# A change to a kernel

A Trainium2 kernel in Tile. Each change is traced through the code before it is run; then its result is given, and at the end why.

## The inputs

The reference program's inputs, by name, type and shape:

~~~text
x: float32 [16, 128, 256]
ctx_2048: float32 [16, 128, 256]
mask_1x1x2048x2048_if1: int32 [1, 1, 256, 256]
L0_attn_w_q: float32 [256, 256]
L0_attn_w_k: float32 [256, 256]
L0_attn_w_v: float32 [256, 256]
L0_attn_w_o: float32 [256, 256]
L0_xattn_wq: float32 [128, 128]
L0_xattn_bq: float32 [128]
L0_xattn_wk: float32 [128, 128]
L0_xattn_bk: float32 [128]
L0_xattn_wv: float32 [128, 128]
L0_xattn_bv: float32 [128]
L0_xattn_wo: float32 [128, 128]
L0_xattn_bo: float32 [128]
L0_ffn_W1: float32 [8, 256, 512]
L0_ffn_b1: float32 [8, 512]
L0_ffn_W2: float32 [8, 512, 512]
L0_ffn_b2: float32 [8, 512]
L0_ffn_W3: float32 [8, 512, 256]
L0_ffn_b3: float32 [8, 256]
L0_ffn_Wg: float32 [256, 8]
L0_ffn_bg: float32 [8]
L1_attn_W_q: float32 [256, 256]
L1_attn_Wd_kv: float32 [64, 256]
L1_attn_W_uv: float32 [256, 64]
L1_attn_W_uk: float32 [256, 64]
L1_attn_W_o: float32 [256, 256]
L1_attn_gamma: float32 [64]
L1_attn_beta: float32 [64]
L1_ffn_W_q: float32 [256, 128]
L1_ffn_keys: float32 [2, 64, 64]
L1_ffn_down_embed: float32 [512, 256]
L1_ffn_up_embed: float32 [512, 256]
L1_ffn_gate_w: float32 [256, 1024]
L1_ffn_up_w: float32 [256, 1024]
L1_ffn_down_w: float32 [1024, 256]
~~~

## The kernel

This version passes the check below. Parts that the changes do not touch are left out, as marked.

~~~python
import math
from contextlib import ExitStack
import concourse.bass as bass
import concourse.tile as tile
from concourse import mybir
from concourse.masks import make_causal_mask, make_identity
from concourse._compat import with_exitstack
F32 = mybir.dt.float32
BF16 = mybir.dt.bfloat16
I32 = mybir.dt.int32
U32 = mybir.dt.uint32
AF = mybir.ActivationFunctionType
ALU = mybir.AluOpType
AX = mybir.AxisListType
PSUM = bass.MemoryType.PSUM
P = 128
# ... lines 17 to 22 left out
CAPS = (672, 640, 592, 560, 536, 512, 492, 476)
CAP = CAPS[0]
@with_exitstack
def kernel_body(ctx: ExitStack, tc: tile.TileContext, a: dict, out: bass.AP):
    nc = tc.nc
    B = a["x"].shape[0]
    NT = B * P
    HALF = NT // 2
    const = ctx.enter_context(tc.tile_pool(name="const", bufs=1))
    xpool = ctx.enter_context(tc.tile_pool(name="xpool", bufs=1))
    wp = ctx.enter_context(tc.tile_pool(name="weights", bufs=1))
    small = ctx.enter_context(tc.tile_pool(name="small", bufs=4))
# ... lines 35 to 39 left out
    x_t.append(load(xpool, [P, D], a["x"][0], "x_0"))
# ... lines 41 to 54 left out
    for b in range(1, B):
        x_t.append(load(xpool, [P, D], a["x"][b], f"x_{b}"))
    def head_columns(pool, keys, heads, name, count=4):
        hd = 32 * 4 * (2 if keys == 1 else 1) // heads
        per = 32 // hd
        tiles = []
        for n in range(count):
            t = pool.tile([P, heads // per * keys, per * (32 + hd)], F32, name=f"{name}_{n}")
            nc.gpsimd.memset(t, 0.0)
            tiles.append(t)
        return tiles
    def value_and_one_columns(pool, name, count):
        tiles = []
        for n in range(count):
# ... lines 69 to 72 left out
            tiles.append(t)
        return tiles
    def max_columns(pool, name):
        tiles = []
        for n in range(2):
            t = pool.tile([P, 2, P], BF16, name=f"{name}_{n}")
            nc.gpsimd.memset(t, 0.0)
            tiles.append(t)
# ... lines 81 to 97 left out
        nc.gpsimd.memset(ones16[:, i, i * 16 : (i + 1) * 16], 1.0)
    v16 = head_columns(cpool, 1, 16, "v16")
    nmx = max_columns(cpool, "nmx")
    pick = const.tile([P, 4, P], BF16, name="pick")
    nc.vector.tensor_copy(pick, hm[:, 6:10].unsqueeze(2).to_broadcast([P, 4, P]))
    above = const.tile([P, P], BF16, name="above")
    nc.gpsimd.memset(above, 1.0)
    nc.gpsimd.affine_select(
        above, above, pattern=[[1, P]], compare_op=ALU.is_gt, fill=0.0, base=0, channel_multiplier=-1
    )
    onesb = const.tile([P, P], BF16, name="onesb")
    nc.gpsimd.memset(onesb, 1.0)
    v8 = value_and_one_columns(w0, "v8", 2)
    iota8 = const.tile([P, 8], F32, name="iota8")
    nc.gpsimd.iota(iota8, [[1, 8]], base=0, channel_multiplier=0, allow_small_or_imprecise_dtypes=True)
    gv = const.tile([P, B, 8], F32, name="gv")
    oh = const.tile([P, B, 2, 8], F32, name="oh")
    place = const.tile([P, B, 2], U32, name="place")
    free = [const.tile([P, 8], F32, name=f"free_{n}") for n in range(2)]
    nc.gpsimd.memset(free[0], 0.0)
    xs = tc.dram_tile([8 * CAP + 8 * NT, D], F32, name="xs")
    ys = tc.dram_tile([sum(CAPS), D], F32, name="ys")
    zero = w0.tile([P, D], F32, name="zero")
    nc.gpsimd.memset(zero, 0.0)
    xw = load(cpool, [P, 6, P], a["xw"], "xw", eng=nc.gpsimd)
    xb = load(cpool, [P, 4], a["xb"], "xb", eng=nc.gpsimd)
    bv2 = load(cpool, [P, D], a["bv2"].partition_broadcast(P), "bv2", eng=nc.gpsimd)
    rope = load(cpool, [P, 2, D], a["rope"], "rope", eng=nc.gpsimd)
# ... lines 126 to 135 stand in the diff
        return w1, w2, w3, b12, b3
    w1q = load(cpool, [P, 2, D], a["l1_wqT"].rearrange("(c p) o -> p c o", p=P), "w1q", eng=nc.gpsimd)
    w1uk = load(cpool, [P, 2, 64], a["l1_wuk"].rearrange("(c p) l -> p c l", p=P), "w1uk", eng=nc.gpsimd)
    w1d = load(cpool, [P, 2, 64], a["l1_wdT"].rearrange("(c p) l -> p c l", p=P), "w1d", eng=nc.gpsimd)
    w1uv = load(cpool, [64, D], a["l1_wuvT"], "w1uv", eng=nc.gpsimd)
    w1o = load(cpool, [P, 2, D], a["l1_woT"].rearrange("(c p) o -> p c o", p=P), "w1o", eng=nc.gpsimd)
    gb = load(wp, [64, 2], a["gb"], "gb", eng=nc.gpsimd)
    fq = load(wp, [P, 2, P], a["f_wq"].rearrange("(c p) o -> p c o", p=P), "fq", eng=nc.gpsimd)
    fkeys = wp.tile([P, 2, 64], F32, name="fkeys")
    for hf in range(2):
        nc.gpsimd.dma_start(fkeys[hf * 64 : (hf + 1) * 64], a["f_keys"].rearrange("t d k -> d t k"))
    for n in range(8 * CAP // P):
        nc.sync.dma_start(xs[n * P : (n + 1) * P, :], zero)
    ordered = [False]
    class Written:
        def __init__(self, engine):
            self.engine = engine
        def __getattr__(self, name):
            def issue(*args, **kw):
                instruction = getattr(self.engine, name)(*args, **kw)
                if ordered[0]:
                    tc.keep_in_program_order(instruction)
                return instruction
            return issue
    vec, act, pool = Written(nc.vector), Written(nc.scalar), Written(nc.gpsimd)
    def statistics(src):
        st = small.tile([P, 6], F32, name="st")
        mv = small.tile([P, 2], F32, name="mv")
        ve = small.tile([P, 1], F32, name="ve")
        rstd = small.tile([P, 1], F32, name="rstd")
# ... lines 166 to 176 left out
    def evacuate(dst, src):
# ... lines 178 to 180 left out
        else:
            nc.scalar.copy(dst, src)
    def mm(*args, **kw):
        tc.keep_in_program_order(nc.tensor.matmul(*args, **kw))
    def turned(out, src, identity):
        tc.keep_in_program_order(nc.tensor.transpose(out, src, identity))
    class InTurn:
        def __init__(self, *pools):
            self.pools, self.n = pools, 0
        def tile(self, *args, **kw):
            self.n += 1
            return self.pools[self.n % len(self.pools)].tile(*args, **kw)
# ... lines 193 to 195 left out
        def tile(self, shape, dtype, name):
            self.n += 1
            half = self.bank[:, self.n % 2, :]
            if dtype == BF16:
                half = half.bitcast(BF16)
            half = half[0 : shape[0], 0 : math.prod(shape[1:])]
            return half if len(shape) == 2 else half.rearrange("p (a b) -> p a b", a=shape[1])
    def attention_tiles(st, ahead):
        scores = st.enter_context(tc.tile_pool(name="ps_st", bufs=2, space=PSUM))
        sums = st.enter_context(tc.tile_pool(name="ps_o", bufs=1, space=PSUM))
        extra = st.enter_context(ExitStack())
        pl = dict(st=scores, o=sums, m=extra.enter_context(tc.tile_pool(name="ps_m", bufs=3, space=PSUM)))
        def switch():
            extra.close()
            pl["st"] = InTurn(scores, scores, extra.enter_context(tc.tile_pool(name="ps_st2", bufs=1, space=PSUM)))
            last = extra.enter_context(tc.tile_pool(name="ps_m2", bufs=1, space=PSUM))
            pl["m"] = Halves(last.tile([P, 2, D], F32, name="ps_half"))
# ... lines 213 to 215 left out
    def by_beats(blocks, switch=None, at=None):
        begin, beats = 0, {}
        for H, lag, score, jobs, order in blocks:
            for i, b in enumerate(order):
                for h in range(H):
                    n = begin + H * i + h
                    beats.setdefault(n, [[], [], []])[0].append((score["beat"], (b, h), 0))
                    beats.setdefault(n + lag, [[], [], []])[0].append((score["beat"], (b, h), 1))
                    beats.setdefault(n + lag + 2, [[], [], []])[1].append((score["sums"], b, h))
                for k, (off, job) in enumerate(jobs):
                    if callable(off):
                        off = off(i)
                    beats.setdefault(begin + H * i + off, [[], [], []])[2].append((begin, k, i, job, b))
            begin += H * len(order)
        for n in sorted(beats):
            if n == at:
                switch()
            scores, sums, jobs = beats[n]
# ... lines 234 to 238 left out
            for _, _, _, job, b in sorted(jobs, key=lambda j: j[:3]):
# ... lines 240 to 242 left out
    def maxima_parts(pl, nm, parts, per):
        at = parts.rearrange("p c (g n) -> p c g n", g=4)
        rest = nm
        for t in range(3):
            part = at[:, :, :, 4 * t : 4 * t + per]
            vec.tensor_copy(part, rest)
            if t < 2:
                left = pl["w"].tile([P, 2, 4, per], F32, name=f"left{t}")
                vec.tensor_tensor(left, rest, part, ALU.subtract)
                rest = left
    def turned_maxima(pl, parts):
        pt = pl["m"].tile([P, 2, P], BF16, name="ps_m")
# ... lines 255 to 257 left out
        act.copy(nmT, pt)
# ... lines 259 to 266 left out
    def sums_out(pl, o):
        out = pl["w"].tile([P, 2, D], F32, name="ol")
        act.copy(out, o)
# ... lines 270 to 277 left out
    def rows_of(g):
        return slice(32 * g, 32 * g + 32)
    def causal_scores(pl, kept, scale=1.0):
        def beat(s, t):
# ... lines 282 to 289 left out
            for on, dst, mask in ((t, t and pt, causT), (s, s and ps, caus)):
                if on:
                    for g in range(2):
                        mm(
# ... lines 294 to 296 left out
            if t:
                for i in range(2):
                    for g in range(2):
                        mm(
# ... lines 301 to 303 left out
            for c in range(2):
                if t:
                    for g in range(2):
                        mm(
# ... lines 308 to 310 left out
                if s:
                    for i in range(2):
                        for g in range(2):
                            mm(
# ... lines 315 to 321 left out
            if t:
                pT = pl["p"].tile([P, 2, 2, 2, P], F32, name="pT")
                act.activation(pT, pt, AF.Exp, scale=scale)
                zt.setdefault("pT", []).append(pT)
        def sums(b, i):
# ... lines 327 to 330 left out
            for c in range(2):
                for g in range(4):
                    mm(
# ... lines 334 to 336 left out
            for g in range(4):
                mm(
# ... lines 339 to 341 left out
        return dict(beat=beat, sums=sums)
    def cross_scores(pl, heads, kept, lag):
        per = heads // 4
        def beat(s, t):
# ... lines 346 to 355 left out
            if t:
                for n in range(2):
                    for g in range(2):
                        mm(
# ... lines 360 to 362 left out
                for g in range(2):
                    mm(
# ... lines 365 to 367 left out
            if s:
                for n in range(2):
                    for g in range(2):
                        mm(
# ... lines 372 to 382 left out
        def sums(b, u):
# ... lines 384 to 389 left out
            first, last = u == 0, u == heads // 2 - 1
            if per == 4:
                for g in range(4):
                    mm(
                        o[rows_of(g), i, :], lhsT=z["v"][:, 4 * kc + g, 2 * i + n, :], rhs=pTs[g // 2][:, g % 2, n, :],
                        start=first, stop=last,
                    )
                return
            for g in range(4):
                mm(
# ... lines 400 to 402 left out
            for g in range(4):
                mm(
                    o[rows_of(g), 1, :], lhsT=ones16[:, 2 * i + n, :], rhs=pTs[g // 2][:, g % 2, n, :],
                    start=False, stop=last,
                )
        return dict(beat=beat, sums=sums)
    def attention_pools(st):
        return dict(
# ... lines 411 to 413 left out
            m=st.enter_context(tc.tile_pool(name="ps_m", bufs=2, space=PSUM)),
# ... lines 415 to 418 left out
    def transposed_pair(pl, dst, src):
        ps = pl["m"].tile([P, 2, P], F32, name="ps_m")
# ... lines 421 to 423 left out
    def padded(pool, heads, name):
        tiles = []
        for n in range(2):
            t = pool.tile([P, 2, (heads + 1) * P], F32, name=f"{name}_{n}")
            nc.gpsimd.memset(t, 0.0)
            tiles.append(t)
# ... lines 430 to 441 left out
    def cross_heads(pl, heads, q, k, v, masked=None):
        hd = P // heads
        per = 32 // hd
# ... lines 445 to 448 left out
        for j in range(per):
            for g in range(4):
                h = g * per + j
                rows = slice(32 * g, 32 * g + 32)
# ... lines 453 to 456 left out
                for qc in range(2):
                    nc.tensor.matmul(
                        ps[:, qc, :], lhsT=q[rows, qc * P : (qc + 1) * P], rhs=k[j][rows, :], start=True, stop=True
# ... lines 460 to 479 left out
                last = j == per - 1 and g == 3 and masked is None
                for kc in range(2):
                    nc.tensor.matmul(
                        o, lhsT=v[:, kc, h * P : (h + 1) * P], rhs=pT[:, kc].rearrange("p c q -> p (c q)"),
                        start=first, stop=(last and kc == 1),
# ... lines 485 to 487 left out
        if masked is not None:
            us = pl["m"].tile([P, 2, P], F32, name="ps_m")
# ... lines 490 to 524 left out
    ps = pprep.tile([P, 4], F32, name="ps_prep")
    nc.tensor.matmul(ps, lhsT=ones, rhs=asum, start=True, stop=True)
# ... lines 527 to 569 left out
    def ternary(pl):
        def quantised(src, tag):
            am = small.tile([P, 1], F32, name="am")
            vec.tensor_reduce(am, src, AX.X, ALU.max, apply_absolute_value=True)
            isx = small.tile([P, 1], F32, name=f"isx_{tag}")
            vec.tensor_scalar(isx, am, EPS, 1.0 / 127.0, ALU.max, ALU.mult)
            sx = small.tile([P, 1], F32, name="sx")
# ... lines 577 to 582 left out
        def turned_integers(qb, tag):
            tp = pl["m"].tile([P, 2, P], BF16, name="ps_m")
# ... lines 585 to 587 left out
            act.copy(qT, tp)
            return qT
        kept = {}
        def tail(last, others):
            return lambda i: last if i >= B - 2 else others
        def quantise(b):
# ... lines 594 to 596 left out
            sv = small.tile([P, 1], F32, name="sv")
            vec.tensor_mul(sv, isx, wmean[:, 2:3])
            kept[b] = qb, diag, sv
        def step(b):
            qb, diag, sv = kept[b]
            xqT = turned_integers(qb, "x")
            ps = pl["m"].tile([P, P], F32, name="ps_m")
            mm(ps, lhsT=ones, rhs=diag, start=True, stop=True)
            row = pl["w"].tile([P, P], F32, name="isx_row")
            act.copy(row, ps)
            kept[b] = xqT, row, sv
        def project(b):
            xqT, row, sv = kept[b]
            pss = [pl["m"].tile([P, 2, D], F32, name="ps_m") for _ in range(2)]
            for i in range(3):
                for oc in range(2):
                    for c in range(2):
                        mm(
# ... lines 615 to 617 left out
            for c in range(2):
                mm(pss[1][:, 1, :], lhsT=xqT[:, c, :], rhs=wqkv[:, c, 3, :], start=(c == 0), stop=(c == 1))
# ... lines 620 to 636 left out
        def turn(b):
            ot = pl["m"].tile([P, 2, P], F32, name="ps_m")
# ... lines 639 to 641 left out
        def out_integers(b):
            qb, iso = kept[b]
            so = small.tile([P, 1], F32, name="so")
            vec.tensor_scalar_mul(so, iso, wmean[:, 3:4])
            kept[b] = turned_integers(qb, "o"), so
        def finish(b):
            oqT, so = kept.pop(b)
            po = pl["m"].tile([P, D], F32, name="ps_m")
            for c in range(2):
                mm(po, lhsT=oqT[:, c, :], rhs=wout[:, c, :], start=(c == 0), stop=(c == 1))
# ... lines 652 to 657 left out
        jobs = [(1, parts), (2, maxima), (6, divide), (-3, step), (tail(14, 9), finish), (tail(8, 7), turn),
                (tail(11, 8), out_integers), (-2, project), (tail(15, 10), scale_rows), (-4, quantise)]
        return 2, 3, causal_scores(pl, kept, qk_scale), jobs, range(B)
# ... lines 661 to 663 left out
        act.activation(t, ps, AF.Identity, bias=xb[:, n : n + 1])
        return t
    def rotated(pl, plain, n, dst):
        t1 = pl["w"].tile([P, D], F32, name="rot_t")
        vec.stream_shuffle(t1, plain, mates)
        t0 = pl[dst].tile([P, D], F32, name=f"rot{n}")
        vec.tensor_tensor(t0, plain, rope[:, 0, :], ALU.mult)
        pool.tensor_tensor(t1, t1, rope[:, 1, :], ALU.mult)
        pool.tensor_tensor(t0, t0, t1, ALU.add)
        return t0
    gates = {}
    together = [list(range(n, min(n + 2, B))) if n < B - 4 else [n] for n in range(0, B - 4, 2)] + [[n] for n in range(max(B - 4, 0), B)]
    group_of = {b: g for g in together for b in g}
    def gate_turn(pl, b):
        pt = pl["m"].tile([P, 2, P], F32, name="ps_m")
        for c in range(2):
            turned(pt[:, c, :], x_t[b][:, c * P : (c + 1) * P], ident)
        group = group_of[b]
        if b == group[0]:
            gates[b] = pl["w"].tile([P, 2, 2, P], F32, name="gate_xT", bufs=2)
        act.copy(gates[group[0]][:, b - group[0]], pt)
    def gate(pl, b):
        group = group_of[b]
        if b != group[-1]:
            return
        N = len(group)
        pools = {1: pl["w"], 2: small}
        xT = gates[group[0]]
        pg = pl["m"].tile([P, N, 8], F32, name="ps_m")
# ... lines 693 to 698 stand in the diff
        vec.tensor_reduce(gm, gw, AX.X, ALU.max, negate=True)
        gs = pools[N].tile([P, N], F32, name=f"gs{N}")
        for k in range(N):
            act.activation(gw[:, k, :], gw[:, k, :], AF.Exp, bias=gm[:, k : k + 1], accum_out=gs[:, k : k + 1])
        gates[group[0]] = gw, gs
    def gate_best(pl, b):
        group = group_of[b]
        if b != group[-1]:
            return
        N = len(group)
        pools = {1: pl["w"], 2: small}
        gw, gs = gates[group[0]]
        vec.reciprocal(gs, gs)
        vec.tensor_tensor(gw, gw, gs.unsqueeze(2).to_broadcast([P, N, 8]), ALU.mult)
        gi = pools[N].tile([P, N, 8], U32, name=f"gi{N}")
        for k in range(N):
            vec.max(gv[:, group[k], :], gw[:, k, :])
            vec.max_index(gi[:, k, :], gv[:, group[k], :], gw[:, k, :])
        gates[group[0]] = gi
    def gate_rows(pl, b):
        group = group_of[b]
        if b != group[-1]:
            return
        N = len(group)
        pools = {1: pl["w"], 2: small}
        span = slice(group[0], group[-1] + 1)
        gi = gates[group[0]]
        gf = pools[N].tile([P, N, 2], F32, name=f"gf{N}")
        vec.tensor_copy(gf, gi[:, :, 0:2])
        vec.tensor_tensor(
            oh[:, span], gf.unsqueeze(3).to_broadcast([P, N, 2, 8]),
            iota8.unsqueeze(1).unsqueeze(1).to_broadcast([P, N, 2, 8]), ALU.is_equal,
        )
        both = pools[N].tile([P, N, 8], BF16, name=f"both{N}")
        vec.tensor_tensor(both, oh[:, span, 0, :], oh[:, span, 1, :], ALU.add)
        gates[group[0]] = gf, both
    def places(pl, b):
        group = group_of[b]
        if b != group[-1]:
            return
        N = len(group)
        pools = {1: pl["w"], 2: small}
        k = together.index(group)
        span = slice(group[0], group[-1] + 1)
        gf, both = gates.pop(group[0])
        pp = pl["m"].tile([P, N + 1, 8], F32, name="ps_m")
        mm(pp[:, 0:N, :], lhsT=above, rhs=both, start=True, stop=False)
        if N == 2:
            mm(pp[:, 1, :], lhsT=onesb, rhs=both[:, 0, :], start=False, stop=False)
        for n in range(N):
            mm(pp[:, N, :], lhsT=onesb, rhs=both[:, n, :], start=False, stop=(n == N - 1))
        at = pools[N].tile([P, N, 8], F32, name=f"at{N}")
        vec.tensor_tensor(at, pp[:, 0:N, :], free[k % 2].unsqueeze(1).to_broadcast([P, N, 8]), ALU.add)
        vec.tensor_tensor(free[(k + 1) % 2], pp[:, N, :], free[k % 2], ALU.add)
        own_at = pools[N].tile([P, N, 2, 8], F32, name=f"own_at{N}")
        vec.tensor_tensor(own_at, oh[:, span], at.unsqueeze(2).to_broadcast([P, N, 2, 8]), ALU.mult)
        pf = pools[N].tile([P, N, 2], F32, name=f"place_f{N}")
        vec.tensor_reduce(pf, own_at, AX.X, ALU.add)
        past = pools[N].tile([P, N, 2], F32, name=f"past{N}")
        vec.tensor_scalar(past, gf, float(NT - CAP), float(8 * CAP), ALU.mult, ALU.add)
        vec.scalar_tensor_tensor(past, pf, float(CAP), past, ALU.is_ge, ALU.mult)
        vec.scalar_tensor_tensor(pf, gf, float(CAP), pf, ALU.mult, ALU.add)
        vec.tensor_tensor(place[:, span, :], pf, past, ALU.add)
    def scatter(c, n):
        pool.indirect_dma_start(
            out=xs[:, :], out_offset=bass.IndirectOffsetOnAxis(ap=place[:, c, n : n + 1], axis=0), in_=x_t[c],
            in_offset=None,
        )
    def scatter_one(b, k):
        group = group_of[b]
        if b == group[-1] and k < 2 * len(group):
            scatter(group[k // 2], k % 2)
    def cross_product(pl, *products):
        po = pl["m"].tile([P, D], F32, name="ps_m")
        for n, (w, oT) in enumerate(products):
            mm(po, lhsT=xw[:, w, :], rhs=oT, start=(n == 0), stop=(n == len(products) - 1))
# ... lines 775 to 779 left out
    def rope_cross_plain(pl):
        kept = {}
        bias_of = {}
        def biases(b):
            if b:
                return
            pb = pl["m"].tile([P, 1], F32, name="ps_m")
            mm(pb, lhsT=xw[:, 3, :], rhs=xb[:, 3:4], start=True, stop=True)
            bias_of["ov"] = const.tile([P, 1], F32, name="bias_ov")
            vec.tensor_tensor(bias_of["ov"], pb, xb[:, 2:3], ALU.add)
        def projected(n, src):
            pq = pl["m"].tile([P, D], F32, name="ps_m")
            mm(pq, lhsT=xw[:, n, :], rhs=src, start=True, stop=True)
            return biased(pl, pq, n)
        def queries(b):
# ... lines 795 to 806 left out
        def values(b):
            pv = pl["m"].tile([P, 2, P], F32, name="ps_m")
            for kc in range(2):
                mm(pv[:, kc, :], lhsT=ctx_t[b][:, kc * P : (kc + 1) * P], rhs=xw[:, 2, :], start=True, stop=True)
            v = kept[b]["v"] = v8[b % 2]
            for n in range(2):
                act.copy(
                    v[:, :, n::2, 8 * n : 8 * n + 8],
                    pv.rearrange("p c (g i n d) -> p (c g) i n d", g=4, i=2, n=2)[:, :, :, n, :],
                )
        def parts(b):
            maxima_parts(pl, kept[b]["nm"], nmx[b % 2], 4)
        def maxima(b):
            kept[b]["nmT"] = turned_maxima(pl, nmx[b % 2])
        def out(b):
            kept[b] = sums_out(pl, kept[b]["o"])
        def spread(b):
            kept[b] = kept[b], sums_on_values(pl, kept[b])
        def invert(b):
            inverted(kept[b][1])
        def divide(b):
            ol, l = kept[b]
            vec.tensor_tensor(l, ol, l, ALU.mult)
        def finish(b):
            oT = kept[b][1]
            kept[b] = cross_product(pl, (4, oT[:, 0, :]), (5, oT[:, 1, :]))
        def residual(b):
            kept[b] = cross_residual(pl, b, kept[b], bias_of["ov"])
        def scale_rows(b):
            xn, stats = kept.pop(b)
            scaled(x_t[b], xn, stats)
# ... lines 838 to 847 stand in the diff
        v8p = padded(pl["v"], 16, "v8p")
        for b in range(B):
            rot = []
            for n, src in ((0, x_t[b]), (1, ctx_t[b])):
                pq = pl["m"].tile([P, D], F32, name="ps_m")
                nc.tensor.matmul(pq, lhsT=xw[:, n, :], rhs=src, start=True, stop=True)
                rot.append(rotated(pl, biased(pl, pq, n), n, "w"))
            z = pl["w"].tile([P, 4, D], F32, name="z")
            for i in range(4):
                nc.vector.tensor_scalar_mul(z[:, i, :], rot[1], hm[:, 2 + i : 3 + i])
            pv = pl["m"].tile([P, 2, P], F32, name="ps_m")
            for kc in range(2):
                nc.tensor.matmul(
                    pv[:, kc, :], lhsT=ctx_t[b][:, kc * P : (kc + 1) * P], rhs=xw[:, 2, :], start=True, stop=True
                )
            vn = pl["w"].tile([P, 2, P], F32, name="v")
            nc.vector.tensor_tensor(vn, pv, bv2.rearrange("p (c d) -> p c d", c=2), ALU.add)
            v = v8p[b % 2]
            nc.vector.tensor_copy(own_channels(v, 16), vn.rearrange("p c (h d) -> p c h d", h=16))
# ... lines 867 to 873 stand in the diff
    taken_out = nc.values_load(n_out[0:1, 0:1], min_val=0, max_val=D * D)
    with tc.If(taken_out == 0) as cmp:
        with ExitStack() as st:
            pl, switch = attention_tiles(st, 4)
            ordered[0] = True
            by_beats([ternary(pl), rope_cross_plain(pl)], switch, 2 * B + 13)
            ordered[0] = False
    with cmp.Else():
        with ExitStack() as st:
            by_beats([ternary(attention_tiles(st, 4)[0])])
        with ExitStack() as st:
            rope_cross_masked(st)
    def experts_by_rank():
        with ExitStack() as st:
            hp = st.enter_context(tc.tile_pool(name="moe_h", bufs=2))
            ps_h = st.enter_context(tc.tile_pool(name="ps_h", bufs=2, space=PSUM))
            ps_x = st.enter_context(tc.tile_pool(name="ps_x", bufs=2, space=PSUM))
            ps_e = st.enter_context(tc.tile_pool(name="ps_e", bufs=2, space=PSUM))
            for r in range(8):
# ... lines 893 to 902 stand in the diff
                    ps = ps_x.tile([P, 2, 2 * P], F32, name="ps_x")
                    for c, m in chunks:
                        if c0 <= c < c0 + 2 * P:
                            for h in range(2):
                                nc.tensor.transpose(
                                    ps[:, h, c - c0 : c - c0 + m], xe[0:m, c // P, h * P : (h + 1) * P], ident[0:m, 0:m]
                                )
                    nc.vector.tensor_copy(xT[:, :, c0 : c0 + n], ps[:, :, 0:n])
                h1 = hp.tile([P, 4, CAP], F32, name="h1")
                h2 = hp.tile([P, 4, CAP], F32, name="h2")
                for w, src, dst, parts, layer in ((w1, xT, h1, 2, 0), (w2, h1, h2, 4, 1)):
                    for hc in range(4):
                        ps = ps_h.tile([P, 2, 512], F32, name="ps_h")
                        for c in range(parts):
                            for n in range(2):
                                nc.tensor.matmul(
                                    ps[:, n, 0:H], lhsT=w[:, c, hc * P : (hc + 1) * P], rhs=src[:, c, n * H : (n + 1) * H],
                                    start=(c == 0), stop=(c == parts - 1),
                                )
                        nc.scalar.activation(
                            dst[:, hc, 0:cap].rearrange("p (n t) -> p n t", n=2), ps[:, :, 0:H], AF.Gelu,
                            bias=b12[:, layer, hc : hc + 1],
                        )
                ye = hp.tile([P, len(chunks), D], F32, name="ye", padded_shape=[P, -(-CAP // P), D])
                for c, m in chunks:
                    ps = ps_e.tile([P, D], F32, name="ps_e")
                    for fc in range(4):
                        nc.tensor.matmul(
                            ps[0:m], lhsT=h2[:, fc, c : c + m], rhs=w3[:, fc, :], start=(fc == 0), stop=(fc == 3)
                        )
                    nc.vector.tensor_add(ye[0:m, c // P, :], ps[0:m], b3[0:m])
                    nc.sync.dma_start(ys[base + c : base + c + m, :], ye[0:m, c // P, :])
            moved = small.tile([P, 8], F32, name="moved")
# ... lines 936 to 941 left out
            nc.vector.scalar_tensor_tensor(moved, iota8, -float(CAP), moved, ALU.mult, ALU.add)
            by = hp.tile([P, B * 2, 8], F32, name="by")
            nc.vector.tensor_tensor(
                by, oh.rearrange("p b n e -> p (b n) e"), moved.unsqueeze(1).to_broadcast([P, B * 2, 8]), ALU.mult
            )
            add = hp.tile([P, B * 2], F32, name="add")
            nc.vector.tensor_reduce(add, by, AX.X, ALU.add)
            at = hp.tile([P, B * 2], F32, name="at_f")
            nc.vector.tensor_copy(at, place.rearrange("p b n -> p (b n)"))
            nc.vector.tensor_tensor(place.rearrange("p b n -> p (b n)"), at, add, ALU.add)
    def experts_on_all():
        with ExitStack() as st:
            sp = st.enter_context(tc.tile_pool(name="moe_s", bufs=1))
            hp = st.enter_context(tc.tile_pool(name="moe_h", bufs=2))
            ps_h = st.enter_context(tc.tile_pool(name="ps_h", bufs=4, space=PSUM))
            ps_e = st.enter_context(tc.tile_pool(name="ps_e", bufs=3, space=PSUM))
            xT = sp.tile([P, 2, NT], F32, name="xT")
            for b in range(B):
# ... lines 960 to 963 left out
            comb = sp.tile([P, B, 8], F32, name="comb")
            com1 = sp.tile([P, B, 8], F32, name="com1")
            for n, t in ((0, comb), (1, com1)):
                nc.vector.tensor_tensor(t, oh[:, :, n, :], gv[:, :, n : n + 1].to_broadcast([P, B, 8]), ALU.mult)
# ... lines 968 to 972 left out
            TB = min(512, NT)
            for e in range(8):
                w1, w2, w3, b12, b3 = load_expert(e)
                for tb in range(NT // TB):
                    cols = slice(tb * TB, (tb + 1) * TB)
                    h1 = hp.tile([P, 4, TB], F32, name="h1")
                    h2 = hp.tile([P, 4, TB], F32, name="h2")
                    for w, src, dst, parts, layer in ((w1, xT[:, :, cols], h1, 2, 0), (w2, h1, h2, 4, 1)):
                        for hc in range(4):
# ... lines 982 to 987 left out
                            nc.scalar.activation(dst[:, hc, :], ps, AF.Gelu, bias=b12[:, layer, hc : hc + 1])
                    for s in range(TB // P):
                        b = tb * (TB // P) + s
                        ps = ps_e.tile([P, D], F32, name="ps_e")
                        for fc in range(4):
                            nc.tensor.matmul(
                                ps, lhsT=h2[:, fc, s * P : (s + 1) * P], rhs=w3[:, fc, :], start=(fc == 0), stop=(fc == 3)
                            )
                        ye = hp.tile([P, D], F32, name="ye")
                        nc.vector.tensor_add(ye, ps, b3)
# ... lines 998 to 1001 left out
    best = const.tile([P, 8], F32, name="best")
    nc.vector.max(best, key)
    rank_e = const.tile([P, 8], U32, name="rank_e")
    nc.vector.max_index(rank_e, best, key)
# ... lines 1006 to 1008 left out
    nc.vector.tensor_tensor(over, best, hm[:, 10:18], ALU.is_gt)
# ... lines 1010 to 1021 left out
    def load_later(shape, name, src):
        t = fw.tile(shape, F32, name=name)
        later.append((t, src))
# ... lines 1025 to 1030 left out
    NR = B // 2
    early = ctx.enter_context(tc.tile_pool(name="ffn_early", bufs=1, side="right"))
    fxT = early.tile([P, 2, NT], F32, name="fxT")
    rt = early.tile([P, NR, 2, 2, 64], F32, name="rt")
# ... lines 1035 to 1037 left out
    with ExitStack() as st:
        pl, switch = attention_tiles(st, 6)
        ps = pl["m"].tile([64, D], F32, name="ps_m")
# ... lines 1041 to 1045 left out
        def fetch(b):
            ye = []
            for n in range(2):
                y = pl["q"].tile([P, D], F32, name=f"y{n}")
                pool.indirect_dma_start(
                    out=y, out_offset=None, in_=ys[:, :],
                    in_offset=bass.IndirectOffsetOnAxis(ap=place[:, b, n : n + 1], axis=0),
                )
                ye.append(y)
# ... lines 1055 to 1061 left out
        def latent_turn(b):
            pt = pl["m"].tile([P, 2, P], F32, name="ps_m")
# ... lines 1064 to 1066 left out
            act.copy(xTb, pt)
# ... lines 1068 to 1073 left out
        def latent(b):
            qz, xTb = kept[b]
            pc = pl["m"].tile([P, 64], F32, name="ps_m")
            for c in range(2):
                mm(pc, lhsT=xTb[:, c, :], rhs=w1d[:, c, :], start=(c == 0), stop=(c == 1))
            raw = pl["w"].tile([P, 64], F32, name="ckv_raw")
            act.copy(raw, pc)
# ... lines 1081 to 1086 left out
        def latent_keys(b):
            qz, ckv = kept[b]
            pt = pl["m"].tile([64, P], F32, name="ps_m")
# ... lines 1090 to 1093 left out
        def operands(b):
            qz, ckvT = kept[b]
            pkv = pl["m"].tile([P, 2, D], F32, name="ps_m")
            for oc in range(2):
                cols = slice(oc * P, (oc + 1) * P)
                mm(pkv[:, 0, cols], lhsT=absT[:, cols], rhs=ckvT, start=True, stop=True)
            mm(pkv[:, 1, :], lhsT=ckvT, rhs=w1uv, start=True, stop=True)
            k = pl["q"].tile([P, 2, P], F32, name="k")
            vec.tensor_copy(k, pkv[:, 0, :].rearrange("p (c t) -> p c t", c=2))
            v = v16[b % 4]
            act.copy(own_columns(v, 16), pkv[:, 1, :].rearrange("p (g i d) -> p g i d", g=8, i=2))
            kept[b] = dict(qz=qz, k=k, v=v)
        def parts(b):
            maxima_parts(pl, kept[b]["nm"], nmx[b % 2], 2)
        def maxima(b):
            kept[b]["nmT"] = turned_maxima(pl, nmx[b % 2])
        def divide(b):
            kept[b] = divided(pl, kept[b]["o"])
        def finish(b):
            oT = kept[b]
            po = pl["m"].tile([P, D], F32, name="ps_m")
            for c in range(2):
                mm(po, lhsT=oT[:, c, :], rhs=w1o[:, c, :], start=(c == 0), stop=(c == 1))
            xn = pl["w"].tile([P, D], F32, name="xn")
            vec.tensor_add(xn, x_t[b], po)
            kept[b] = xn, statistics(xn)
        def scale_rows(b):
            xn, stats = kept.pop(b)
            scaled(x_t[b], xn, stats)
        def load_one(b):
            if b >= B - len(later):
                act.dma_start(*later[b - B + len(later)])
        latent_block = (
# ... lines 1127 to 1133 stand in the diff
            z = pl["q"].tile([P, 2, D], F32, name="z", bufs=4)
            for i in range(2):
                pool.tensor_scalar_mul(z[:, i, :], x_t[b], hm[:, i : i + 1])
            kept1[b] = dict(qz=z, k=ctx_t[b])
        def values(b):
            pv = pl["m"].tile([P, 2, P], F32, name="ps_m")
            for c in range(2):
                turned(pv[:, c, :], ctx_t[b][:, c * P : (c + 1) * P], ident)
            v = kept1[b]["v"] = v16[(2 * b + b // NR) % 4]
            act.copy(own_columns(v, 16), pv.rearrange("p c (g i d) -> p (c g) i d", g=4, i=2))
        def cross_parts(b):
            maxima_parts(pl, kept1[b]["nm"], nmx[b // NR], 2)
        def cross_maxima(b):
            kept1[b]["nmT"] = turned_maxima(pl, nmx[b // NR])
        def cross_out(b):
            kept1[b] = sums_out(pl, kept1[b]["o"])
        def cross_invert(b):
            inverted(kept1[b][:, 1, :])
        def cross_add(b):
            ol = kept1[b]
            xn = pl["w"].tile([P, D], F32, name="xn")
            vec.tensor_tensor(xn, ol[:, 0, :], ol[:, 1, :], ALU.mult)
            vec.tensor_add(xn, x_t[b], xn)
            kept1[b] = xn, statistics(xn)
        def cross_scale(b):
            xn, stats = kept1.pop(b)
            scaled(x_t[b], xn, stats)
        def turn_block(b):
            ps = pl["m"].tile([P, 2, P], F32, name="ps_m")
            for c in range(2):
                turned(ps[:, c, :], x_t[b][:, c * P : (c + 1) * P], ident)
            act.copy(fxT[:, :, b * P : (b + 1) * P], ps)
        routes = {}
        def route(b):
            R = b - NR
            if R < 0:
                return
            pq = pl["m"].tile([P, 2, P], F32, name="ps_m")
            for t in range(2):
                tok = slice((t * NR + R) * P, (t * NR + R + 1) * P)
                for c in range(2):
# ... lines 1175 to 1189 stand in the diff
                return
            for hf in range(2):
                for t in range(2):
                    vec.max(sv[:, R, hf, t, :], rt[:, R, hf, t, :])
            vec.tensor_tensor(
                al[:, R], sv[:, R, :, 0, :].unsqueeze(3).to_broadcast([P, 2, 8, 8]),
                sv[:, R, :, 1, :].unsqueeze(2).to_broadcast([P, 2, 8, 8]), ALU.add,
            )
            for hf in range(2):
                vec.max(sc[:, R, hf, :], al[:, R, hf].rearrange("p i j -> p (i j)"))
# ... lines 1200 to 1207 stand in the diff
        by_beats([latent_block, cross_block], switch, 2 * B + 8)
        ordered[0] = False
    attn.close()
    with ExitStack() as st:
        sp = st.enter_context(tc.tile_pool(name="ffn_s", bufs=1))
        gp = st.enter_context(tc.tile_pool(name="ffn_g", bufs=3))
        ap = st.enter_context(tc.tile_pool(name="ffn_a", bufs=3))
        ps_h = st.enter_context(tc.tile_pool(name="ps_f", bufs=4, space=PSUM))
        ps_t = st.enter_context(tc.tile_pool(name="ps_x", bufs=2, space=PSUM))
        ps_o = st.enter_context(tc.tile_pool(name="ps_y", bufs=2, space=PSUM))
        first = st.enter_context(ExitStack())
        hp = first.enter_context(tc.tile_pool(name="ffn_h", bufs=2))
        TB = min(512, NT)
        eT = sp.tile([P, 4, NT], F32, name="eT")
        counts = sp.tile([P, NR, 2, 3], F32, name="counts")
        def act(*args, **kw):
            tc.keep_in_program_order(nc.scalar.activation(*args, **kw))
        def weights(R):
            all512 = [P, 2, 8, 64]
            S = hp.tile(all512, F32, name="S", bufs=1)
            nc.vector.tensor_tensor(
                S, rt[:, R, :, 0, 0:8].unsqueeze(3).to_broadcast(all512),
                rt[:, R, :, 1, :].unsqueeze(2).to_broadcast(all512), ALU.add,
            )
            top = hp.tile([P, 2], F32, name="top")
            nc.vector.tensor_scalar_mul(top, sc[:, R, :, 0], -1.0)
            w8 = hp.tile([P, 2, 8], F32, name="w8")
# ... lines 1235 to 1237 left out
            for hf in range(2):
                one = top[:, hf : hf + 1]
                act(w8[:, hf, :], sc[:, R, hf, :], AF.Exp, bias=one, accum_out=z[:, hf : hf + 1])
                act(wl[:, hf, :], al[:, R, hf].rearrange("p i j -> p (i j)"), AF.Exp, bias=one)
                act(ex[:, hf, :], S[:, hf].rearrange("p a b -> p (a b)"), AF.Exp, bias=one)
# ... lines 1243 to 1245 left out
            for hf in range(2):
                nc.vector.max_index(si[:, hf, :], sv[:, R, hf, 0, :], rt[:, R, hf, 0, :])
# ... lines 1248 to 1251 left out
            nc.vector.tensor_tensor(
                m, al[:, R], sc[:, R, :, 7:8].unsqueeze(3).to_broadcast([P, 2, 8, 8]), ALU.is_ge
# ... lines 1254 to 1256 left out
            nc.vector.tensor_reduce(counts[:, R, :, 0], m.rearrange("p h i j -> p h (i j)"), AX.X, ALU.add)
            nc.vector.tensor_reduce(counts[:, R, :, 1], mo.rearrange("p h i j -> p h (i j)"), AX.X, ALU.add)
# ... lines 1259 to 1263 left out
            for hf in range(2):
                M = hp.tile([P, 512], BF16, name="M", bufs=1)
                nc.vector.tensor_scalar(
                    M, S[:, hf].rearrange("p a b -> p (a b)"), sc[:, R, hf, 7:8], None, ALU.is_ge
                )
                none = hp.tile([P, 512], BF16, name="none", bufs=1)
                nc.scalar.activation(none, M, AF.Copy, accum_out=counts[:, R, hf, 2:3])
                nc.vector.scalar_tensor_tensor(E[:, hf, :], M, rz[:, hf : hf + 1], ex[:, hf, :], ALU.mult, ALU.mult)
                nc.vector.scalar_tensor_tensor(
                    E[:, hf, 511:512], rest[:, hf : hf + 1], rz[:, hf : hf + 1], E[:, hf, 511:512], ALU.mult, ALU.add
                )
            return E
        def turn_weights(R, hf, E):
# ... lines 1277 to 1279 left out
            nc.scalar.copy(eT[:, :, bass.ds(2 * R * P + hf, P, step=2)], ps)
        def gate_up(tb, ic):
            cols = slice(tb * TB, (tb + 1) * TB)
            pg = ps_h.tile([P, TB], F32, name="ps_f")
            pu = ps_h.tile([P, TB], F32, name="ps_f")
            for w, pd in ((fgw, pg), (fuw, pu)):
                for c in range(2):
                    mm(pd, lhsT=w[:, c, ic * P : (ic + 1) * P], rhs=fxT[:, c, cols], start=(c == 0), stop=(c == 1))
            g = ap.tile([P, TB], F32, name="g")
            act(g, pg, AF.Silu)
# ... lines 1290 to 1298 left out
        for R in range(NR + 1):
            if R < NR:
                E[R] = weights(R)
            some_gate_up(3 if R < NR else 0)
            if R:
                for hf in range(2):
                    turn_weights(R - 1, hf, E[R - 1][:, hf, :])
# ... lines 1306 to 1311 left out
        ps = ps_o.tile([P, 1], F32, name="ps_y")
        mm(ps, lhsT=ones, rhs=odds, start=True, stop=True)
# ... lines 1314 to 1316 left out
        def chosen_one_by_one(st):
# ... lines 1318 to 1321 left out
            for R in range(NR):
                for hf in range(2):
                    sv = ep.tile([P, 2, 8], F32, name="sv1")
                    si = ep.tile([P, 2, 8], U32, name="si1")
                    for t in range(2):
                        nc.vector.max(sv[:, t, :], rt[:, R, hf, t, :])
                        nc.vector.max_index(si[:, t, :], sv[:, t, :], rt[:, R, hf, t, :])
# ... lines 1329 to 1369 left out
                    turn_weights(R, hf, acc)
# ... lines 1371 to 1375 left out
        def down(tb):
            cols = slice(tb * TB, (tb + 1) * TB)
            aT = hp.tile([P, 4, TB], F32, name="aT")
            for ec in range(4):
                ps = ps_h.tile([P, TB], F32, name="ps_f")
                for c in range(2):
                    mm(ps, lhsT=fdn[:, c, ec * P : (ec + 1) * P], rhs=fxT[:, c, cols], start=(c == 0), stop=(c == 1))
# ... lines 1383 to 1386 left out
        def finish(tb, aT):
            for s in range(TB // P):
                b = tb * (TB // P) + s
                tok = slice(s * P, (s + 1) * P)
                po = ps_o.tile([P, D], F32, name="ps_y")
                for ic in range(8):
                    mm(po, lhsT=gTs[tb][:, ic, tok], rhs=fdw[:, ic, :], start=(ic == 0), stop=False)
                for ec in range(4):
                    mm(po, lhsT=aT[:, ec, tok], rhs=fup[:, ec, :], start=False, stop=(ec == 3))
# ... lines 1396 to 1400 left out
        for tb in range(NT // TB):
            if tb + 1 < NT // TB:
                some_gate_up(8 if tb + 2 >= NT // TB else 0)
                aTs.append(down(tb + 1))
            finish(tb, aTs[tb])
def layouts(inputs):
    import numpy as np
    i = {k: np.asarray(v) for k, v in inputs.items()}
    row = np.arange(P)
# ... lines 1410 to 1422 left out
    for n in range(2):
        pairs.append(np.where((row % 32 < 16)[:, None], wo.T[(row // 32 * 32 + 16 * n + row % 16)], np.float32(0.0)))
    mask = i["mask_1x1x2048x2048_if1"][0, 0]
    return {
# ... lines 1427 to 1442 left out
        "b12": np.stack([i[f"L0_ffn_b{n}"].reshape(8, 4, P).transpose(0, 2, 1) for n in (1, 2)], 2),
        "b3": i["L0_ffn_b3"],
# ... lines 1445 to 1458 left out
def kernel(**inputs):
# ... lines 1460 to 1464 left out
    for name, v in layouts(inputs).items():
        v = np.ascontiguousarray(v)
        arrays[f"in_{name}_dram"] = v
        args[name] = nc.dram_tensor(
# ... lines 1469 to 1476 left out
~~~

## The check

Each version is built for the chip and then run in the instruction-level simulator with its race detector on. The run must end, and the outputs must be finite and agree with the reference within bounds. A version can fail by a data race, a semaphore race, a deadlock, NaN or inf, wrong values, a read of memory that it has not written, or a refusal by the build. The simulator fills memory that was never written with NaN and refuses most reads of bytes that still belong to an earlier tile. Tile gives a tile its slot at its first write; tiles of one tag take their slots in the order in which the code first writes them, while other ready work may be reordered; a deadlock over slots is found when the kernel is built.

## Change 1, to the kernel above

~~~diff
--- before.py
+++ after.py
@@ -126,10 +126,11 @@
     ctx_t = [load(cpool, [P, D], a["ctx"][b], f"ctx_{b}", eng=nc.gpsimd) for b in range(B)]
     wg = load(cpool, [P, 2, 8], a["wg"].rearrange("(c p) n -> p c n", p=P), "wg", eng=nc.gpsimd)
     bg = load(cpool, [P, 8], a["bg"].partition_broadcast(P), "bg", eng=nc.gpsimd)
-    def load_expert(e):
+    def load_expert(e, between=lambda: None):
         one = bass.ds(e, 1)
         w1 = load(mw, [P, 2, 512], a["W1"][one].rearrange("o (c p) h -> p (o c) h", p=P), "w1", eng=nc.sync)
         b12 = load(mw, [P, 2, 4], a["b12"][one].rearrange("o p l h -> p (o l) h"), "b12", eng=nc.sync)
+        between()
         w2 = load(mw, [P, 4, 512], a["W2"][one].rearrange("o (c p) h -> p (o c) h", p=P), "w2", eng=nc.sync)
         w3 = load(mw, [P, 4, D], a["W3"][one].rearrange("o (c p) h -> p (o c) h", p=P), "w3", eng=nc.sync)
         b3 = load(mw, [P, D], a["b3"][one].rearrange("o d -> (o d)").partition_broadcast(P), "b3", eng=nc.sync)
@@ -693,6 +694,14 @@
         for k in range(N):
             for c in range(2):
                 mm(pg[:, k, :], lhsT=xT[:, k, c, :], rhs=wg[:, c, :], start=(c == 0), stop=(c == 1))
+        gates[group[0]] = pg
+    def gate_weights(pl, b):
+        group = group_of[b]
+        if b != group[-1]:
+            return
+        N = len(group)
+        pools = {1: pl["w"], 2: small}
+        pg = gates[group[0]]
         gw = pools[N].tile([P, N, 8], F32, name=f"gw{N}")
         vec.tensor_tensor(gw, pg, bg.unsqueeze(1).to_broadcast([P, N, 8]), ALU.add)
         gm = pools[N].tile([P, N], F32, name=f"gm{N}")
@@ -838,10 +847,15 @@
         jobs = [(7, parts), (9, maxima), (20, out), (22, spread), (23, invert), (24, divide), (-13, biases), (-12, keys),
                 (-11, turn_keys), (-8, queries), (-7, turn_queries), (-6, one_head_left), (6, values), (26, finish),
                 (27, residual), (28, scale_rows)]
-        for beat, part in ((29, gate_turn), (36, gate), (42, gate_best), (44, gate_rows), (50, places)):
-            jobs.append((beat, lambda b, part=part: part(pl, b)))
+        def sooner(others, last):
+            return lambda i: last if len(group_of[i]) == 1 else others
+        for others, last, part in (
+            (29, 29, gate_turn), (39, 31, gate), (40, 32, gate_weights), (42, 33, gate_best), (44, 33, gate_rows),
+            (47, 34, places),
+        ):
+            jobs.append((sooner(others, last), lambda b, part=part: part(pl, b)))
         for k in range(4):
-            jobs.append((51 + 2 * k, lambda b, k=k: scatter_one(b, k)))
+            jobs.append((sooner(49 + 2 * k, 35 + 2 * k), lambda b, k=k: scatter_one(b, k)))
         return 8, 11, cross_scores(pl, 16, kept, 11), jobs, range(B)
     def rope_cross_masked(st):
         pl = attention_pools(st)
@@ -867,7 +881,7 @@
             oT = cross_heads(pl, 16, rot[0], [z[:, i, :] for i in range(4)], v, dict(masked, v=vn))
             xn, stats = cross_residual(pl, b, cross_product(pl, (3, oT.rearrange("p c q -> p (c q)"))), xb[:, 2:3])
             scaled(x_t[b], xn, stats)
-            for part in (gate_turn, gate, gate_best, gate_rows, places):
+            for part in (gate_turn, gate, gate_weights, gate_best, gate_rows, places):
                 part(pl, b)
             for k in range(4):
                 scatter_one(b, k)
@@ -893,10 +907,11 @@
                 e = nc.values_load(rank_e[0:1, r : r + 1], engines=[mybir.EngineType.SP], min_val=0, max_val=7)
                 cap, H, base = CAPS[r], CAPS[r] // 2, sum(CAPS[:r])
                 chunks = [(c, min(P, cap - c)) for c in range(0, cap, P)]
-                w1, w2, w3, b12, b3 = load_expert(e)
                 xe = hp.tile([P, len(chunks), D], F32, name="xe", padded_shape=[P, -(-CAP // P), D])
-                for c, m in chunks:
-                    nc.sync.dma_start(xe[0:m, c // P, :], xs[bass.ds(e * CAP + c, m), :])
+                def load_rows():
+                    for c, m in chunks:
+                        nc.sync.dma_start(xe[0:m, c // P, :], xs[bass.ds(e * CAP + c, m), :])
+                w1, w2, w3, b12, b3 = load_expert(e, load_rows)
                 xT = hp.tile([P, 2, CAP], F32, name="xeT")
                 for c0 in range(0, cap, 2 * P):
                     n = min(2 * P, cap - c0)
@@ -1127,7 +1142,7 @@
             2, 3, causal_scores(pl, kept),
             [(1, parts), (2, maxima), (6, divide), (7, finish), (8, scale_rows), (-2, operands), (-3, latent_keys),
              (-4, scale_latent), (-5, latent), (-6, latent_turn), (-7, scale_combined), (-8, combine),
-             (lambda i: -10 - min(i, 4), fetch), (0, load_one)], range(B),
+             (lambda i: -10 - min(i, 1), fetch), (0, load_one)], range(B),
         )
         kept1 = {}
         def queries(b):
@@ -1175,15 +1190,16 @@
                     mm(pq[:, t, :], lhsT=fq[:, c, :], rhs=fxT[:, c, tok], start=(c == 0), stop=(c == 1))
             q = routes[R] = pl["w"].tile([P, 2, P], F32, name="fq_T")
             act.copy(q, pq)
-        def score(hf, b):
+        def score(b):
             R = b - NR
             if R < 0:
                 return
-            ps = pl["m"].tile([P, 2, 64], F32, name="ps_m")
-            rows = slice(hf * 64, hf * 64 + 64)
-            for t in range(2):
-                mm(ps[:, t, :], lhsT=routes[R][rows, t, :], rhs=fkeys[rows, t, :], start=True, stop=True)
-            act.copy(rt[:, R, hf], ps)
+            ps = pl["m"].tile([P, 4, 64], F32, name="ps_m")
+            for hf in range(2):
+                rows = slice(hf * 64, hf * 64 + 64)
+                for t in range(2):
+                    mm(ps[:, 2 * hf + t, :], lhsT=routes[R][rows, t, :], rhs=fkeys[rows, t, :], start=True, stop=True)
+            act.copy(rt[:, R].rearrange("p h t k -> p (h t) k"), ps)
         def best(b):
             R = b - NR
             if R < 0:
@@ -1200,8 +1216,7 @@
         cross_block = (
             4, 6, cross_scores(pl, 8, kept1, 6),
             [(3, cross_parts), (4, cross_maxima), (11, cross_out), (12, cross_invert), (13, cross_add), (14, cross_scale),
-             (1, values), (-2, queries), (18, turn_block), (19, route), (23, lambda b: score(0, b)),
-             (25, lambda b: score(1, b)), (26, best)],
+             (1, values), (-2, queries), (18, turn_block), (19, route), (23, score), (25, best)],
             [b for R in range(NR) for b in (R, NR + R)],
         )
         ordered[0] = True
~~~

### Trace

1. The diff, hunk by hunk.
- `load_expert` gains a callback `between()`, called after the loads of `w1` and `b12`; sync queue, pool `mw`.
- `gate` is cut in two: `gate` keeps the matmuls into `pg` (`ps_m`) and stores it in `gates`; the new `gate_weights` reads it and writes `gw`, `gm`, `gs`.
- The job offsets of the gating chain and of `scatter_one` now depend on `len(group_of[i])`; touches `ps_m`, `gate_xT`, `free`, `place`, `xs`.
- The masked branch calls `gate_weights` after `gate`.
- The loads of `xe` from `xs` move between `b12` and `w2`.
- The offset of `fetch` becomes `-10 - min(i, 1)`; tags `y0`, `y1`.
- `score` does both halves in one call: one tile `[P, 4, 64]`, four matmuls, one copy into `rt[:, R]`.
- The job list of `cross_block` has `(23, score), (25, best)`.

2. `load_expert` and `load_rows`. `load_rows` is called inside the same trip of `r`, so `chunks`, `xe` and `e` are current. The DMAs are unchanged in shape: for r=0, cap=672, chunks start at 0,128,...,640, the last with m=32. The transposes read `xe` later in code, so the dependency is tracked. `experts_on_all` uses the default callback. The sync queue order changes, but `xe` (bufs=2) waits only on transposes two trips back, which need no later sync load.

3. Order inside the gating chain. The mask name gives 2048, which suggests B=16; the value is read from `a["x"]`. With B=16 the groups are pairs (0,1)...(10,11) and singles 12..15. H=8, so a job of block b lands at beat 8b+off. Pairs: 29, 39, 40, 42, 44, 47, scatters 49..55, rising. Singles: 29, 31, 32, 33, 33, 34, scatters 35, 37. `gate_best` and `gate_rows` share beat 33; the sort key is `(begin, k, i)` and `gate_best` has the lower k, so it runs first and `gates[group[0]]` holds `gi` when `gate_rows` reads it.

4. Order of `places` across groups, since `free[k % 2]` chains them. Pair (0,1): 8+47=55. Pair (2,3): 71. Pair (10,11): 88+47=135. Single 12: 96+34=130. Single 13: 138. Does single 12 overtake pair (10,11)? It does: 130 < 135. In the passing code both used 50, giving 138 then 146.
Indices: pairs have k=0..5, single 12 has k=6. `places` for k=6 reads `free[0]` and writes `free[1]`. `free[0]` should have been written by k=5, at 135. At 130 it holds what k=3 wrote: k=4 (b=9, beat 119) read `free[0]` and wrote `free[1]`. So k=6 reads the total through group 3 and writes `free[1]` = total(0..3)+c6, over total(0..4). Then k=5 reads `free[1]` and writes `free[0]` = total(0..3)+c6+c5. At 138, k=7 reads `free[1]` = total(0..3)+c6. So group 6 takes the same `xs` rows as group 4, and group 7 the same as group 5. The counts of groups 4 and 5 are lost from the final total. Everything is written and finite, and no read is of unwritten bytes.

5. Consequence of step 4. The scatters of different tokens name the same rows of `xs`. Each scatter declares `out=xs[:, :]`, so the write-after-write dependency is on the whole tensor and is tracked. The later token overwrites the earlier, and both fetch one row of `ys`: wrong values whenever `taken_out == 0` and `experts_by_rank` run. The final `free` is too small, which makes an overflow to `experts_on_all` less likely. This holds only if the group count is as assumed; for any even B ≥ 6 the last pair ends at B-5, at 8(B-5)+47=8B+7, and single B-4 is at 8(B-4)+34=8B+2, so the overtaking is general.

6. Lifetime of `pg` between `gate` and `gate_weights`. Before `switch`, `ps_m` has 3 slots. After it, `Halves` hands out alternating halves of one tile by plain slicing, so a third request overwrites the first. `switch` comes at beat 2B+13=45 overall; the cross block begins at 2B=32, so the whole gating chain uses `Halves`. Are two further `ps_m` requests made between `gate` and `gate_weights`? Residues mod 8 of jobs that take `ps_m`: maxima 1, biases 3 (b=0 only), keys 4, queries 0, values 6, finish 2, gate_turn 5, gate 7, places 7 for pairs and 2 for singles. Pairs: `gate` at residue 7, `gate_weights` at residue 0. At residue 0 `queries` has lower k and runs first; its body is left out, and through `projected` it would take one half, the other one. On residue 7, after `gate`, `places` (47) has higher k: pair b at 8b+39 and pair b-1 at 8(b-1)+47 coincide, but b-1 is even and returns early. For singles, `gate` of 12 is at 127 and `places` of pair 11 at 135, where `gate` of 13 also sits: 104+31=135. There `gate`(13) takes half A, `places`(11) half B. At 136, `queries` is for 8b-8=136, b=18, beyond range; no request. `gate_weights`(13) then reads half A intact. At 127, `gate` has b=11 (88+39) and b=12 (96+31): two halves, both read at 128, where `queries` would need b=17, absent. This closes, given one request in `queries`.

7. `score`. `hf=0` reads `routes[R][0:64]` and `fkeys[0:64]`; `hf=1` reads partitions 64..127. These are K=64 matmuls in two different row tiles, (0,0) and (64,0). The tile is 4×64×4 = 1024 bytes per partition, exactly one half of `[P, 2, D]` F32 when D=256, inside one bank, all 128 partitions. The four matmuls are issued back to back on TensorE with nothing between the second and third. The Trainium skill, "PSUM — Partial Sum Buffer", states that different row tiles may not access the same bank at once, that software must synchronise them, and that such writes raise the collision error at four or more columns; here there are 64. `keep_in_program_order` gives queue order, and row tiles run concurrently in the array. Before the change, each half had its own call two beats apart, with an `act.copy` of the same bank between them. That separation is gone. Matmul (hf=0,t=1) and matmul (hf=1,t=0) collide on bank × quadrant, first at R=0. The `start=True` flags are harmless since nothing accumulates. `best` at 25 follows the copy at 23.

8. `fetch`. Offsets: i=0 beat -10, i=1 beat -9, i=5 beat -1, against `combine` at 2i-8. The lead shrinks to 3 beats, so fewer `y` slots are live, and each fetch still precedes its `combine`.

9. Weighing. Step 4 corrupts values early but is only seen at the final comparison. Step 7 is a bank conflict on every schedule, met during the run, with the race detector on, so it is reported before outputs are compared. The forecast is a PSUM bank conflict in `score`, with wrong values second and a refusal at build third.

Verdict before the run: it fails with a data race (chance of passing: 4 in 100).

### Result

The version failed with a data race.

~~~text
PsumBankConflict: PSUM bank conflict (core 0): PE WRITE(ps_half_22647) and the earlier PE WRITE(ps_half_22647) both use PSUM bank 7, partitions 0-31, and nothing orders them: the earlier instruction is PE instruction #7288 and engine PE is only synchronized with PE instructions through #7264. PSUM collision: two Tensor Engine matmuls from different row tiles (stationary operands at SBUF partitions 0 and 64, tiling mode 64x128) write the same PSUM bank quadrant (partitions 0-127 and 0-127) without ordering. The PE array runs different row tiles of one tiling mode concurrently; on trn2 this is NRT error 1004 (PSUM_COLLISION) at 4 or more fp32 columns per matmul and silently wrong sums at 1-2 columns.
Prior Instruction I-23285 :  PE Matmult out=[dt.float32@ps_half_22647_set+320:[[512, 128], [1, 64]]] in=[dt.float32@fkeys_250_set+64:[[128, 64], [1, 64]], dt.float32@fq_T_23152_set+128:[[256, 64], [1, 128]]] start_tensor_calc=True stop_tensor_calc=True tile_size=(64, 128) tile_position=(0, 0) 
Current Instruction I-23286 :  PE Matmult wait:S[DMASW6_49]>=64 out=[dt.float32@ps_half_22647_set+384:[[512, 128], [1, 64]]] in=[dt.float32@fkeys_250_set+8192:[[128, 64], [1, 64]], dt.float32@fq_T_23152_set+16384:[[256, 64], [1, 128]]] start_tensor_calc=True stop_tensor_calc=True tile_size=(64, 128) tile_position=(64, 0) 
~~~

## Trying a fix

Step 7 found it: I-23285 is hf=0, t=1 at column 320; I-23286, hf=1, t=0 at 384, both in ps_half's bank 7. A per-half copy can order them; separate ps_m requests would share that bank. Step 4's overtaking at 130 before 135 needs mending too.

~~~diff
--- before.py
+++ after.py
@@ -852,9 +852,9 @@
         for others, last, part in (
             (29, 29, gate_turn), (39, 31, gate), (40, 32, gate_weights), (42, 33, gate_best), (44, 33, gate_rows),
-            (47, 34, places),
+            (47, 40, places),
         ):
             jobs.append((sooner(others, last), lambda b, part=part: part(pl, b)))
         for k in range(4):
-            jobs.append((sooner(49 + 2 * k, 35 + 2 * k), lambda b, k=k: scatter_one(b, k)))
+            jobs.append((sooner(49 + 2 * k, 41 + 2 * k), lambda b, k=k: scatter_one(b, k)))
         return 8, 11, cross_scores(pl, 16, kept, 11), jobs, range(B)
     def rope_cross_masked(st):
@@ -1200,5 +1200,5 @@
                 for t in range(2):
                     mm(ps[:, 2 * hf + t, :], lhsT=routes[R][rows, t, :], rhs=fkeys[rows, t, :], start=True, stop=True)
-            act.copy(rt[:, R].rearrange("p h t k -> p (h t) k"), ps)
+                act.copy(rt[:, R, hf], ps[:, 2 * hf : 2 * hf + 2, :])
         def best(b):
             R = b - NR
~~~

The first copy waits for hf=0's matmuls, and Tile's bank tracking makes hf=1's wait for that copy. With B=16, places(12) moves to beat 136, after places(11) at 135; scatters start at 41. Offset 39 would make two requests between gate(13) and gate_weights(13); at 40, gate_weights(13) precedes the second. The main risk is a left-out body, likely queries, that takes more than one half of ps_half. A pass is likely. Chance of passing: 86 in 100.

The patched version passed the check.

The pass agrees with the per-half copy ordering the two row tiles; the patched version was not run on a chip. The patch cures the fault but gives up the single copy into `rt[:, R]` and the adjacency of the four matmuls. `places` and `scatter_one` of single blocks run six beats later than in the change. No run tested those hunks alone. The forecast's risk in `queries` rests on left-out lines.

## Why change 1 failed

The deciding rule comes from the message and from the Trainium skill, "PSUM — Partial Sum Buffer": different row tiles may not write one bank quadrant at once, and software must synchronise them. At 64 columns a chip would raise error 1004. Before the change, `act.copy(rt[:, R, hf], ps)` stood between the two halves.

The second fault has its own rule: the `free[k % 2]` buffers carry a running total, so `places` must run in the order of `k`, across pairs and singles alike. One offset for all blocks kept that order before the change.

The trace in hindsight. Step 7 decided it. The message settles two doubts: D=256 (rows of 512 elements), and `score` draws from `ps_half`. "First at R=0" is likely but not named.

Steps 3, 4 and 6 rested on B=16, guessed from the mask name, and counted beats from the start of the cross block. Step 5 recounted the overtaking for any even B of at least 6, but it assumed that the scatters onto `xs` are ordered and leaned on left-out lines for the overflow test. Step 6 assumed one `ps_m` request in the left-out `queries`.

The overtaking of step 4 recounts correctly, but the failing run stopped before any values were compared, and the patched version mends it together with the conflict. No run showed its wrong values.

To carry over. When matmuls are brought together in one PSUM bank, compare the start partitions of their operands: different row tiles of one tiling mode, here those at 0 and 64 in mode 64x128, writing one bank quadrant need an ordering beyond queue order. Check whether the merge removed the evacuating copy that stood between them. When offsets differ between groups, recount the order of every job that carries a running total.
